# A change to a kernel

A Trainium2 kernel in raw Bass. Each change is traced through the code before it is run; then its result is given, and at the end why.

## The inputs

From the reference program:

~~~python
kernel_name = 'mk_sandwich_d1_jaxref_r8_2447eb'
_drawn_inputs = setup_inputs
def setup_inputs(seed: int=0):
    np.random.seed(seed)
    _w = jnp.asarray
    def _L0_attn_setup():
        import jax, jax.numpy as jnp
        import numpy as np
        EMBED_DIM = 256
        N_HEADS = 16
        HEAD_DIM = EMBED_DIM // N_HEADS
        B, T = (2, 256)
        def rope(x, pos):
            half = HEAD_DIM // 2
            freqs = 10000.0 ** (-jnp.arange(half, dtype=jnp.float32) / half)
            theta = pos[:, None].astype(jnp.float32) * freqs[None, :]
            sin = jnp.sin(theta)[None, None, :, :]
            cos = jnp.cos(theta)[None, None, :, :]
            x1 = x[..., 0::2]
            x2 = x[..., 1::2]
            return jnp.concatenate([x1 * cos - x2 * sin, x1 * sin + x2 * cos], axis=-1)
        key = jax.random.key(seed)
        k1, k2, k3, k4, k5 = jax.random.split(key, 5)
        bound_qkv = 1.0 / np.sqrt(EMBED_DIM)
        return {'x': jax.random.normal(k1, (B, T, EMBED_DIM), dtype=jnp.float32), 'w_qkv': jax.random.uniform(k2, (3 * EMBED_DIM, EMBED_DIM), minval=-bound_qkv, maxval=bound_qkv), 'b_qkv': jax.random.uniform(k3, (3 * EMBED_DIM,), minval=-bound_qkv, maxval=bound_qkv), 'w_out': jax.random.uniform(k4, (EMBED_DIM, EMBED_DIM), minval=-bound_qkv, maxval=bound_qkv), 'b_out': jax.random.uniform(k5, (EMBED_DIM,), minval=-bound_qkv, maxval=bound_qkv)}
    _L0_attn_in = _L0_attn_setup()
    def _L0_ffn_setup():
        import jax, jax.numpy as jnp
        import numpy as np
        B, S, D, H = (4, 256, 256, 1024)
        def fwht(x):
            orig_shape = x.shape
            n = orig_shape[-1]
            x = x.reshape(-1, n)
            h = 1
            while h < n:
                xb = x.reshape(-1, n // (2 * h), 2, h)
                a = xb[:, :, 0, :]
                b = xb[:, :, 1, :]
                x = jnp.stack([a + b, a - b], axis=2).reshape(-1, n)
                h *= 2
            scale = jnp.asarray(1.0 / np.sqrt(n), dtype=x.dtype)
            return (x * scale).reshape(orig_shape)
        key = jax.random.key(seed)
        kx, k1, k2, k3 = jax.random.split(key, 4)
        x = jax.random.normal(kx, (B, S, D), dtype=jnp.float32)
        W1 = jax.random.normal(k1, (H, D), dtype=jnp.float32) * (1.0 / np.sqrt(D))
        W2 = jax.random.normal(k2, (D, H), dtype=jnp.float32) * (1.0 / np.sqrt(H))
        W3 = jax.random.normal(k3, (H, D), dtype=jnp.float32) * (1.0 / np.sqrt(D))
        return {'x': x, 'W1': W1, 'W2': W2, 'W3': W3}
    _L0_ffn_in = _L0_ffn_setup()
    _d = {'L0_attn_x': _L0_attn_in['x'], 'L0_attn_w_qkv': _L0_attn_in['w_qkv'], 'L0_attn_b_qkv': _L0_attn_in['b_qkv'], 'L0_attn_w_out': _L0_attn_in['w_out'], 'L0_attn_b_out': _L0_attn_in['b_out'], 'L0_ffn_W1': _L0_ffn_in['W1'], 'L0_ffn_W2': _L0_ffn_in['W2'], 'L0_ffn_W3': _L0_ffn_in['W3']}
    _x0 = _d['L0_attn_x']
    _d['L0_attn_x'] = jax.random.normal(jax.random.fold_in(jax.random.key(seed), 1), (4, 512, 256), dtype=_x0.dtype)
    del _x0
    return _d
def setup_inputs(seed=0):
    import zlib
    import numpy as np
    out = dict(_drawn_inputs(seed))
    spreads = {}
    factors = {}
    for name, (base, spread) in spreads.items():
        noise = np.random.default_rng([zlib.crc32(name.encode()), seed]).standard_normal(out[name].shape)
        drawn = base * np.exp(spread * noise) if base else spread * noise
        out[name] = jnp.asarray(drawn.astype(out[name].dtype))
    for name, factor in factors.items():
        out[name] = (out[name] * factor).astype(out[name].dtype)
    return out
~~~

## The kernel

This version passes the check below. Parts that the changes do not touch are left out, as marked.

~~~python
from contextlib import ExitStack
import concourse.bass as bass
from concourse import mybir
F32 = mybir.dt.float32
F32R = mybir.dt.float32r
BF16 = mybir.dt.bfloat16
ALU = mybir.AluOpType
ACT = mybir.ActivationFunctionType
AX = mybir.AxisListType
BATCHES, TOKENS, DIM, HIDDEN, HEADS = 4, 512, 256, 1024, 16
HEAD = DIM // HEADS
P = 128
TILES = TOKENS // P
CH = DIM // P
HCH = HIDDEN // P
PAIRS = HEADS // 2
GROUPS = HEADS // 4
HALF = HEAD // 2
EPS = 1e-5
X_BANK = [0, 1, 2, 5]
H_BANK = [5, 3, 5, 3]
N_BANK = [5, 7, 5, 7]
Y_BANK = [6, 4]
# ... lines 24 to 48 stand in the diff
FIRST_MIX = "e0 c0 q0 e1 c1 q1 r0 q2 t0 r1 e2 c2 q3 t1 e3 c3 r2 t2 r3 t3".split()
MIX_LAST = """o0 o1 d0 d1 n0 n1 l0 l1 o2 d2 y0 s0 n2 o3 y1 l2 d3 s1 n3 y2 v0 l3 y3 s2 s3 v1 R0 R1 w0 R2 R3 w1 N0
    N1 N2 N3 H0 L0 H1 L1 H2 L2 H3 L3 u0 u1 u2 u3""".split()
def feed_forward_steps(units_after):
    steps, units = [], iter(range(N_UNITS if units_after else 0))
    early = 0
    def some(n):
        nonlocal early
        for _ in range(n):
            steps.append(("unit", next(units), 0))
            early += 1
# ... lines 60 to 72 left out
            steps.append(("gate", a, 0))
    rest = [("unit", n, 0) for n in units]
    z = [("z", 0, 0), ("z", 0, 1), ("ln_z", 0, 0), ("z", 0, 2), ("z", 0, 3), ("ln_z", 0, 1)]
# ... lines 76 to 90 stand in the diff
         "z0": range(2), "z1": range(2, 4)}
LN_STEPS = {n: 2 * len(r) + 1 for n, r in NORMS.items()}
def layer_kernel(nc, x, w_qkv, b_qkv, w_out, b_out, w1, w3, w2, rope, hadamard, eye, mask, selector, out):
    ctx = ExitStack()
    with ctx:
        def sb(name, shape, dt=F32):
            return ctx.enter_context(nc.sbuf_tensor(name, shape, dt))
        def sem(name):
            return ctx.enter_context(nc.semaphore(name))
        wqkv_s = sb("wqkv_s", [P, 2, CH, 3 * DIM], F32R)
        wo_s = sb("wo_s", [P, 2, CH, DIM], F32R)
        w1_s = sb("w1_s", [P, 2, CH, HIDDEN], F32R)
        w3_s = sb("w3_s", [P, 2, CH, HIDDEN], F32R)
        w2_s = sb("w2_s", [P, 2, HCH, DIM], F32R)
        bias_s = sb("bias_s", [P, 4 * DIM], F32R)
        sixty_fourth = sb("sixty_fourth", [P, P], F32R)
        rope_t = sb("rope_t", [P, TILES, 2, 2 * HALF])
        ident = sb("ident", [P, P])
# ... lines 109 to 116 stand in the diff
            sb(name, [P, words])
            def place(tensor, shape, dt=F32, word=0):
                words_used = 1
                for n in shape[1:]:
                    words_used *= n
                assert word + words_used // (2 if dt == BF16 else 1) <= words
                return nc.alloc_sbuf_tensor_at(tensor, shape, dt, offset=start + 4 * word)
            return place
        place = arena("attend_arena", PROBS * P_COLS)
        probs = place("probs", [P, PROBS, P_COLS])
        qk_s = place("qk_s", [P, 2, 4, TOKENS], F32R)
        qk_b = place("qk_b", [P, 2, 512], word=4096)
        rot = place("rot", [P, 2, 512], word=5120)
        rot_s = place("rot_s", [P, 512], word=6144)[:, :]
        gate = place("gate", [P, 2, TOKENS], word=6656)
        hid_s = place("hid_s", [P, 2, 2, TOKENS], F32R, word=7680)
        raw_bias = place("raw_bias", [P, 4 * DIM], word=9216)[:, :]
        bias_h = place("bias_h", [P, 4 * DIM], F32R, word=10240)[:, :]
        raw_wqkv = place("raw_wqkv", [P, CH * 3 * DIM], word=6656)[:, :]
        raw_wo = place("raw_wo", [P, CH * DIM], word=8192)[:, :]
# ... lines 137 to 144 stand in the diff
        o_t = sb("o_t", [P, GROUPS, TOKENS])
        xa = sb("xa", [P, TILES, DIM])
        xy = sb("xy", [P, 2, TILES, DIM])
# ... lines 148 to 155 stand in the diff
        minus_half = sb("minus_half", [P, TILES])
        spare = sb("spare", [P, 1])
        rstd = {n: sb("rstd_" + n, [P, TILES]) for n in ("x", "y", "h", "z")}
        shift = {n: sb("shift_" + n, [P, TILES]) for n in ("x", "y", "h", "z")}
        scratch = nc.dram_tensor("qk_scratch", [2, 2 * DIM, TOKENS], F32, kind="Internal").ap()
        q_words, k_words = q_t[:, :, :].bitcast(F32), k_t[:, :, :].bitcast(F32)
# ... lines 162 to 173 stand in the diff
        S = {n: sem("s_" + n) for n in names}
        block = ctx.enter_context(nc.Block())
        def bank(n, cols=512):
            return ps[:, n, 0:cols]
        def triple(eng, o, lhs, rhs, first, last, skip=False):
            for n, (i, j) in enumerate(((0, 0), (0, 1), (1, 0))):
                ins = eng.matmul(o, lhs(i), rhs(j), start=first and n == 0, stop=last and n == 2,
                                 skip_group_check=skip)
            return ins
        @block.sync
        def _(sp):
            def load_x(b):
                xv = x[bass.ds(b * TOKENS, TOKENS), :].rearrange("(t p) d -> p t d", p=P)
                sp.dma_start(xa[:, :, :], xv).then_inc(S["x_in"], 16)
            def load_xr(b):
                xv = x[bass.ds(b * TOKENS, TOKENS), :].rearrange("(t p) d -> p t d", p=P)
                sp.dma_start(xr, xv).then_inc(S["xr_in"], 16)
            def pack_qk(b, early_send):
                def halves(half):
                    return slice(half * TOKENS // 2, (half + 1) * TOKENS // 2)
                def send(half):
                    for s, done in ((0, "qk_h"), (1, "qk_l")):
                        sp.wait_ge(S[done], b * TILES + (half + 1) * TILES // 2)
                        sp.dma_start(scratch[s, :, halves(half)].rearrange("(c p) t -> p c t", p=P),
                                     qk_s[:, s, :, halves(half)].bitcast(F32))\
                          .then_inc(S["scratch_in" if half == 0 else "scratch_in_late"], 16)
# ... lines 200 to 220 stand in the diff
                else:
                    fetch_q(0)
# ... lines 223 to 225 left out
            def store(b):
                for half in range(2):
                    tiles = slice(2 * half, 2 * half + 2)
# ... lines 229 to 235 stand in the diff
            sp.dma_start(ident[:, :], eye).then_inc(S["eye_in"], 16)
            sp.dma_start(raw_bias[:, 0:3 * DIM], b_qkv.partition_broadcast(P)).then_inc(S["bias_in"], 16)
            sp.dma_start(raw_bias[:, 3 * DIM:], b_out.partition_broadcast(P)).then_inc(S["bias_in"], 16)
            sp.dma_start(had, hadamard).then_inc(S["const_in"], 16)
            sp.dma_start(raw_w2.rearrange("p (c n) -> p c n", c=HCH),
                         w2.rearrange("(c p) n -> p c n", p=P)).then_inc(S["w2_in"], 16)
            sp.dma_start(rope_t[:, :, :, :].rearrange("p t a b -> p t (a b)"),
                         rope.rearrange("(t p) a -> p t a", p=P)).then_inc(S["const_in"], 16)
            sp.dma_start(mask_f, mask).then_inc(S["const_in"], 16)
# ... lines 245 to 251 stand in the diff
            load_xr(0)
            pack_qk(1, EARLY_SEND[1])
            for b in range(1, BATCHES - 1):
                load_x(b + 1)
                store(b - 1)
                sp.wait_ge(S["out_sent"], b * 32)
# ... lines 258 to 260 left out
            sp.wait_ge(S["out_sent"], (BATCHES - 1) * 32)
            load_xr(BATCHES - 1)
            store(BATCHES - 1)
            sp.wait_ge(S["out_sent"], 32 * BATCHES)
        @block.tensor
        def _(pe):
            def turn_x(b, t):
                pe.wait_ge(S["norm_x"], b * TILES + t + 1)
                for c in range(CH):
                    ins = pe.transpose(ps[:, X_BANK[t], c * P:c * P + P], xa[:, t, c * P:c * P + P], ident[:, :])
                ins.then_inc(S["turned_x"], 1)
            def qkv(b, t):
# ... lines 273 to 284 left out
                for c in range(CH):
                    triple(pe, ps[:, 2, 0:DIM], lhs(c), lambda s: wqkv_s[:, s, c, 2 * DIM:3 * DIM], c == 0, False)
                pe.matmul(ps[:, 2, 0:DIM], sixty_fourth[:, :], bias_s[:, 2 * DIM:3 * DIM], start=False, stop=True)\
                  .then_inc(S["v_done"], 1)
            def turn_qk(b, t):
                pe.wait_ge(S["rotated"], b * TILES + t + 1)
                if t >= 1:
                    pe.wait_ge(S["qk_l"], b * TILES + t)
                for c in range(4):
# ... lines 294 to 334 stand in the diff
                    if g == 0:
                        pe.wait_ge(S["norm_z"], b * TILES + TILES)
                    pe.wait_ge(S["masked"], b * HEADS + 4 * g + 4)
                    if g >= 2:
                        pe.wait_ge(S["o_copied"], b * GROUPS + g - 1)
                for j in range(4):
                    h = 4 * g + j
                    ins = pe.matmul(ps[32 * j:32 * j + 32, 6 + g % 2, kt * P:TOKENS], v_t[:, kt, h, :],
                                    probs[:, h % PROBS, KEY_COL[kt]:KEY_COL[kt] + TOKENS - kt * P],
                                    start=(kt == 0), stop=(kt == TILES - 1), skip_group_check=True)
# ... lines 345 to 355 stand in the diff
                        pe.wait_ge(S["exp_done"], b * HEADS + HEADS)
                        for t in range(TILES):
# ... lines 358 to 360 left out
            def turn_o(b, t):
# ... lines 362 to 365 left out
                for g in range(GROUPS):
                    ins = pe.transpose(ps[:, 3 + t % 2, g * P:g * P + P], o_t[:, g, t * P:t * P + P], ident[:, :])
                ins.then_inc(S["turned_o"], 1)
            def turn_n(b, t):
# ... lines 370 to 372 left out
                for c in range(CH):
                    ins = pe.transpose(ps[:, N_BANK[t], c * P:c * P + P], y[:, t, c * P:c * P + P], ident[:, :])
                ins.then_inc(S["turned_n"], 1)
            def out_product(b, t):
# ... lines 377 to 383 left out
                pe.matmul(o, sixty_fourth[:, :], bias_s[:, 3 * DIM:4 * DIM], start=False, stop=t % 2 == 1,
                          skip_group_check=True).then_inc(S["y_done"], 1)
            def turn_h(b, t):
# ... lines 387 to 389 left out
                for c in range(CH):
                    ins = pe.transpose(ps[:, H_BANK[t], c * P:c * P + P], y[:, t, c * P:c * P + P], ident[:, :])
                ins.then_inc(S["turned_h"], 1)
# ... lines 393 to 409 left out
            def up(b, a, i):
                half, n = i // 2, i % 2
                if a == 0 and n == 0:
                    pe.wait_ge(S["xt2_l"], b * TILES + 2 * half + 2)
# ... lines 414 to 416 left out
                for k in range(CH):
                    ins = triple(pe, ps[:, 2 * (a % 2) + n, c], lambda s: w[:, s, k, a * P:a * P + P],
                                 lambda s: xt2[:, s, k, c], k == 0 and half == 0, k == CH - 1 and half == 1, skip=True)
                if i == 3:
                    ins.then_inc(S["up_done"], 1)
            def down(b, a, t):
                if t == 0:
                    pe.wait_ge(S["hid_l"], b * HCH + a + 1)
                ins = triple(pe, ps[:, 6 + t // 2, (t % 2) * DIM:(t % 2) * DIM + DIM],
                             lambda s: hid_s[:, a % 2, s, t * P:t * P + P], lambda s: w2_s[:, s, a, :],
                             a == 0 and t % 2 == 0, a == HCH - 1 and t % 2 == 1, skip=True)
                if a == HCH - 1 and t == TILES // 2 - 1:
                    ins.then_inc(S["down_half"], 1)
                if t == TILES - 1:
                    ins.then_inc(S["down_done"], 1)
# ... lines 432 to 439 left out
            def transform(c):
                for i in range(HCH):
                    sign = bin(i & c).count("1") % 2
                    for s in range(2):
                        ins = pe.matmul(ps[:, c // 2, (c % 2) * DIM:(c % 2) * DIM + DIM], had_s[:, sign, :],
                                        w2_s[:, s, i, :], start=(c % 2 == 0 and i == 0 and s == 0),
                                        stop=(c % 2 == 1 and i == HCH - 1 and s == 1), skip_group_check=True)
                ins.then_inc(S["transformed"], 1)
# ... lines 448 to 450 left out
            pe.wait_ge(S["split_l"], 1)
            pe.wait_ge(S["bias_h"], 2)
            pe.wait_ge(S["bias_l"], 1)
            mix(-1, FIRST_MIX)
            pe.wait_ge(S["had_made"], 2)
            pe.wait_ge(S["w2_l"], 1)
            pe.wait_ge(S["v_copied"], TILES)
            for c in range(HCH):
# ... lines 459 to 470 stand in the diff
            for b in range(BATCHES - 1):
                attend(b, True)
                mix(b, MIX)
# ... lines 474 to 478 left out
        def _(act):
            def high(b, t, turned, src, dst, done):
                act.wait_ge(S[turned], b * TILES + t + 1)
                act.activation(dst, src, ACT.Copy).then_inc(S[done], 1)
# ... lines 483 to 488 left out
            def copy_qkv(b, t):
# ... lines 490 to 493 left out
                act.activation(qk_b[:, t % 2, :], bank(t % 2), ACT.Copy).then_inc(S["qk_copied"], 1)
                act.wait_ge(S["v_done"], b * TILES + t + 1)
                act.activation(v_t[:, t, :, 0:HEAD], ps[:, 2, 0:DIM].rearrange("p (h d) -> p h d", h=HEADS), ACT.Copy)\
                   .then_inc(S["v_copied"], 1)
            def exps(b, h):
                if h >= PROBS:
                    act.wait_ge(S["pv_done"], b * GROUPS + (h - PROBS) // 4 + 1)
                act.wait_ge(S["st_done"], b * HEADS + h + 1)
                src = ps[:, 3 * (h % 2):3 * (h % 2) + 3, :].rearrange("p a n -> p (a n)")[:, 0:P_COLS]
# ... lines 503 to 508 left out
            def hid_high(b, a):
                act.wait_ge(S["hidden"], b * HCH + a + 1)
                if a >= 2:
# ... lines 512 to 529 stand in the diff
                    if m[0] == "q":
                        copy_qkv(b + 1, t)
                    elif m[0] == "r":
                        qk_high(b + 1, t)
                    elif m[0] == "n":
                        high(b, t, "turned_n", two(ps[:, N_BANK[t], 0:DIM]), xt2[:, 0, :, t * P:t * P + P], "on_h")
                    elif m == "N0":
                        act.activation(spare[:, :], minus_half[:, 0:1], ACT.Silu)
                    elif m[0] == "H":
                        high(b, t, "turned_h", two(ps[:, H_BANK[t], 0:DIM]), xt2[:, 0, :, t * P:t * P + P], "xt2_h")
                    elif m == "u3":
                        silu(b, 0)
            def feed_forward(b, steps):
                for kind, n, i in steps:
                    if kind == "up" and i == 3:
                        silu(b, n)
                    elif kind == "gate":
                        hid_high(b, n)
                        if n == HCH - 1:
                            act.activation(spare[:, :], minus_half[:, 0:1], ACT.Exp)
                    elif kind == "unit":
                        score_unit(b + 1, n, UNIT_BANKS)
# ... lines 552 to 562 stand in the diff
            act.activation(bias_h, raw_bias, ACT.Copy).then_inc(S["bias_h"], 1)
            act.activation(bias_s[0:P // 2, :], raw_bias[0:P // 2, :], ACT.Copy)
            act.wait_ge(S["eye_in"], 16)
            act.activation(sixty_fourth[:, :], ident[:, :], ACT.Identity, scale=0.0, bias=2.0 / P).then_inc(S["bias_h"], 1)
# ... lines 567 to 569 left out
            act.activation(w2_s[:, 0, :, :].rearrange("p c n -> p (c n)"), raw_w2, ACT.Copy).then_inc(S["w2_h"], 1)
            mix(-1, FIRST_MIX)
            act.wait_ge(S["w_in"], 48)
# ... lines 573 to 582 stand in the diff
                                   ps[:, 0:4, :].rearrange("p a n -> p (a n)"), ACT.Copy, scale=W2_SCALE)\
                       .then_inc(S["transformed_h"], 1)
            def iteration(b, order, steps):
                for h in range(HEADS):
                    exps(b, h)
                if order is MIX:
                    for t in range(TILES):
                        xt_high(b + 1, t)
                mix(b, order)
# ... lines 592 to 597 left out
        def _(pool):
            def root(b, which):
# ... lines 600 to 607 left out
                if which[0] == "z":
                    pool.wait_ge(S["ln_" + which], 2 * b + 1)
                    pool.tensor_tensor(s, s, shift["y"][:, tiles], ALU.add).then_inc(S["ln_" + which], 1)
            def rope_products(b, t):
# ... lines 612 to 617 left out
                for e in range(2):
                    ins = pool.tensor_tensor(o[:, :, e, :], src[:, :, 1 - e, :],
                                             tab[:, 1, e, :].unsqueeze(1).broadcast_to([P, 2 * HEADS, HALF]), ALU.mult)
                ins.then_inc(S["roped_s"], 1)
            def hid_low(b, a):
                pool.wait_ge(S["hid_h"], b * HCH + a + 1)
# ... lines 624 to 634 stand in the diff
                head = probs[:, h % PROBS, :]
                v = bass.AP(tensor=head.tensor, offset=head.offset, ap=[head.ap[0], [512, 3], [1, P]])
# ... lines 637 to 639 left out
                pool.affine_select(out=v, in_=v, compare_op=ALU.is_ge, fill=0.0, base=0,
                                   pattern=[[1, P]], channel_multiplier=-1).then_inc(S["masked"], 1)
            def iteration(b, order, steps):
                for h in range(HEADS):
# ... lines 644 to 649 stand in the diff
                    elif m[0] in "vw":
                        root(b, {"v": "y", "w": "h"}[m[0]] + m[1])
                for kind, n, i in steps:
                    if kind == "gate":
                        hid_low(b, n)
                    elif kind == "unit":
                        max_low(b + 1, n)
                    elif kind == "ln_z":
# ... lines 658 to 664 stand in the diff
                if m[0] == "e":
                    rope_products(0, int(m[1]))
            for n, (w, raw) in enumerate(((wo_s, raw_wo), (w3_s, raw_w3))):
                pool.wait_ge(S["split_h"], n + 3)
                pool.tensor_tensor(w[:, 1, :, :].rearrange("p c n -> p (c n)"), raw,
                                   w[:, 0, :, :].rearrange("p c n -> p (c n)").bitcast(F32), ALU.subtract)\
                    .then_inc(S["split_l"], 1)
            for n in range(N_UNITS):
                max_low(0, n)
            for b in range(BATCHES - 1):
                iteration(b, MIX, STEPS)
            iteration(BATCHES - 1, MIX_LAST, STEPS_LAST)
        @block.vector
        def _(dve):
            def tile_stats(which, t, src):
                dve.bn_stats(stats[which][:, t - NORMS[which][0], :], src).then_inc(S["var_" + which], 1)
            def variance(b, which):
                done, tiles, steps = S["var_" + which], len(NORMS[which]), LN_STEPS[which]
                for n in range(tiles):
                    dve.wait_ge(done, b * steps + n + 1)
                    dve.bn_aggr(mv[which][:, n, :], stats[which][:, n, :]).then_inc(done, 1)
                dve.wait_ge(done, b * steps + 2 * tiles)
                dve.tensor_scalar(mv[which][:, :, 1], mv[which][:, :, 1], EPS, None, ALU.add).then_inc(done, 1)
            def low(b, t, ready, src, h, dst, done):
                dve.wait_ge(S[ready], b * TILES + t + 1)
                dve.tensor_tensor(dst, src, h.bitcast(F32), ALU.subtract).then_inc(S[done], 1)
# ... lines 691 to 695 left out
            def qk_low(b, t):
                c = slice(t * P, t * P + P)
                low(b, t, "qk_h", two(ps[:, 7, :]), qk_s[:, 0, :, c], qk_s[:, 1, :, c], "qk_l")
            def rope_cos(b, t):
                dve.wait_ge(S["qk_copied"], b * TILES + t + 1)
                if t >= 2:
                    dve.wait_ge(S["turned_qk"], b * TILES + t - 1)
                dve.tensor_tensor(rot[:, t % 2, :].rearrange("p (h e) -> p h e", e=HEAD),
                                  qk_b[:, t % 2, :].rearrange("p (h e) -> p h e", e=HEAD),
                                  rope_t[:, t, 0, :].unsqueeze(1).broadcast_to([P, 2 * HEADS, HEAD]), ALU.mult)\
                   .then_inc(S["roped_c"], 1)
            def rotate(b, t):
                dve.wait_ge(S["roped_s"], b * TILES + t + 1)
# ... lines 709 to 727 stand in the diff
                dve.tensor_copy(o_t[:, g, :], bank(6 + g % 2)).then_inc(S["o_copied"], 1)
            def norm_x(b):
                dve.wait_ge(S["ln_x"], b + 1)
                for t in range(TILES):
                    dve.tensor_scalar(xa[:, t, :], xa[:, t, :], rstd["x"][:, t:t + 1], shift["x"][:, t:t + 1],
                                      ALU.mult, ALU.subtract).then_inc(S["norm_x"], 1)
            def sums(b, t):
# ... lines 735 to 737 left out
                src = ps[:, 3 + t % 2, :].rearrange("p (h d) -> p h d", h=HEADS)
                dve.reciprocal(recip[:, t % 2, :], src[:, :, HEAD]).then_inc(S["recips"], 1)
# ... lines 740 to 747 left out
            def mix(b, order):
                for m in order:
# ... lines 750 to 772 left out
                    elif m[0] == "R":
                        dve.wait_ge(S["ln_y%d" % (t // 2)], b + 1)
                        dve.scalar_tensor_tensor(out=xr[:, t, :], in0=projected(t), scalar=rstd["y"][:, t:t + 1],
                                                 in1=xr[:, t, :], op0=ALU.mult, op1=ALU.add).then_inc(S["resid"], 1)
# ... lines 777 to 779 left out
                    elif m[0] == "N":
                        dve.wait_ge(S["ln_h%d" % (t // 2)], b + 1)
                        dve.tensor_scalar(y[:, t, :], xr[:, t, :], rstd["h"][:, t:t + 1], shift["h"][:, t:t + 1],
                                          ALU.mult, ALU.subtract).then_inc(S["norm_h"], 1)
                    elif m[0] == "L":
                        low(b, t, "xt2_h", two(ps[:, H_BANK[t], 0:DIM]), xt2[:, 0, :, c], xt2[:, 1, :, c], "xt2_l")
            def feed_forward(b, steps):
                for kind, n, i in steps:
# ... lines 788 to 801 left out
                    elif kind == "norm_z":
                        dve.wait_ge(S["ln_z%d" % (i // 2)], 2 * b + 2)
                        dve.scalar_tensor_tensor(out=y[:, i, :], in0=ps[:, 6 + i // 2, (i % 2) * DIM:(i % 2) * DIM + DIM],
                                                 scalar=rstd["z"][:, i:i + 1], in1=xr[:, i, :],
                                                 op0=ALU.mult, op1=ALU.add).then_inc(S["norm_z"], 1)
# ... lines 807 to 815 left out
            def iteration(b, order, steps):
# ... lines 817 to 819 left out
                if order is MIX:
# ... lines 821 to 823 left out
                if order is MIX:
# ... lines 825 to 827 left out
                mix(b, order)
                feed_forward(b, steps)
            def split(w, raw, n):
                dve.wait_ge(S["split_h"], n)
# ... lines 832 to 838 stand in the diff
            norm_x(0)
            dve.wait_ge(S["bias_h"], 1)
            for t in range(TILES):
                xt_low(0, t)
            dve.tensor_tensor(bias_s[P // 2:P, :], raw_bias[P // 2:P, :], bias_h[P // 2:P, :].bitcast(F32), ALU.subtract)\
               .then_inc(S["bias_l"], 1)
            dve.wait_ge(S["const_in"], 48)
            dve.tensor_copy(had_s[:, 0, :], had).then_inc(S["had_made"], 1)
            dve.tensor_scalar(had_s[:, 1, :], had, -1.0, None, ALU.mult).then_inc(S["had_made"], 1)
            dve.wait_ge(S["w2_h"], 1)
            dve.tensor_tensor(w2_s[:, 1, :, :].rearrange("p c n -> p (c n)"), raw_w2,
                              w2_s[:, 0, :, :].rearrange("p c n -> p (c n)").bitcast(F32), ALU.subtract)\
               .then_inc(S["w2_l"], 1)
            mix(-1, FIRST_MIX)
            dve.tensor_copy(ident_r[:, :], ident[:, :]).then_inc(S["eyes_made"], 1)
            dve.memset(mask_row[:, 0:TOKENS - P], 0.0).then_inc(S["mask_made"], 1)
            dve.tensor_copy(mask_row[:, TOKENS - P:], mask_f).then_inc(S["mask_made"], 1)
            dve.wait_ge(S["mask_made"], 2)
            split(w1_s, raw_w1, 2)
            for n in range(N_UNITS):
                score_unit(0, n, FIRST_UNIT_BANKS)
                if n == FIRST_W2_PARTS[1]:
                    dve.wait_ge(S["transformed_h"], 1)
                    dve.scalar_tensor_tensor(out=w2_s[:, 1, :, :].rearrange("p c n -> p (c n)"),
                                             in0=ps[:, 0:4, :].rearrange("p a n -> p (a n)"), scalar=W2_SCALE,
                                             in1=w2_s[:, 0, :, :].rearrange("p c n -> p (c n)").bitcast(F32),
                                             op0=ALU.mult, op1=ALU.subtract).then_inc(S["transformed_l"], 1)
# ... lines 866 to 868 left out
def kernel(**inputs):
# ... lines 870 to 874 left out
    order = np.arange(3 * DIM).reshape(3, HEADS, HALF, 2)
    order = np.concatenate([order[:2].transpose(0, 1, 3, 2).reshape(-1), order[2].reshape(-1)])
# ... lines 877 to 882 left out
    sel = np.zeros((2, HEADS, HEADS), np.float32)
# ... lines 884 to 905 left out
~~~

## The check

Each version is built for the chip and then run in the instruction-level simulator with its race detector on. The run must end, and the outputs must be finite and agree with the reference within bounds. A version can fail by a data race, a semaphore race, a deadlock, NaN or inf, wrong values, a read of memory that it has not written, or a refusal by the build. The simulator fills memory that was never written with NaN and refuses most reads of bytes that still belong to an earlier tile.

## Change 1, to the kernel above

~~~diff
--- before.py
+++ after.py
@@ -24,25 +24,28 @@
 PV_LAG = 6
 SCALE = HEAD ** -0.5
 W2_SCALE = HIDDEN ** -0.5
-QK_ROWS = 3 * 2 * HEAD
-MAX_ROWS = 2 * HEADS
+BLOCK = 4 * HEAD
+MAX_AT = 2 * HEAD
+Q_SLOTS = ((0, 0), (1, 0), (3, 1))
+K_SLOTS = ((0, 0), (1, 1), (3, 0))
+FETCHED = 16 * 2 * (len(Q_SLOTS) + len(K_SLOTS))
 KEY_COL = [0, 512, 1024, 896]
 P_COLS = 1280
 UNITS = []
 for _qt in range(TILES):
     _n = TILES // (_qt + 1)
-    UNITS += [("scores", _qt, list(range(h, h + _n))) for h in range(0, HEADS, _n)]
+    UNITS += [("scores", _qt, list(range(a, a + _n))) for a in range(0, PAIRS, _n)]
 N_SCORES = len(UNITS)
 for _qt in range(TILES):
     _last = max(i for i, u in enumerate(UNITS) if u[0] == "scores" and u[1] == _qt)
-    UNITS.insert(min(_last + 5, len(UNITS)), ("turn", _qt, []))
+    UNITS.insert(min(_last + 3, len(UNITS)), ("turn", _qt, []))
 N_UNITS = len(UNITS)
 SCORE_NO = [sum(u[0] == "scores" for u in UNITS[:n]) for n in range(N_UNITS)]
 def unit_banks(early):
-    banks = [4 + n % 2 for n in range(min(early, N_UNITS))]
-    order = [0, 1, 2, 3, 4, 5]
-    banks += [order[n % 6] for n in range(N_UNITS - len(banks))]
-    return banks[:-1] + [5]
+    banks = [4 for n in range(min(early, N_UNITS))]
+    order = [0, 2, 4]
+    banks += [order[n % 3] for n in range(N_UNITS - len(banks))]
+    return banks[:-1] + [4]
 MIX = """o0 o1 d0 d1 n0 n1 q0 l0 l1 e0 c0 o2 d2 y0 o3 s0 n2 y1 l2 d3 s1 n3 y2 v0 l3 q1 r0 y3 s2 s3 e1 c1 t0
     v1 e2 c2 q2 R0 r1 R1 w0 R2 R3 t1 q3 w1 r2 e3 c3 N0 N1 N2 t2 r3 N3 t3 H0 L0 H1 L1 H2 L2 H3 L3 u0 u1
     u2 u3""".split()
@@ -76,15 +79,14 @@
     for half in range(2):
         z += [(kind, 0, 2 * half + t) for kind in ("norm_z", "final") for t in range(2)]
     return steps + rest + z, early
-UNITS_AFTER = [(0, 0, 0), (3, 2, 0), (1, 3, 0), (4, 1, 0), (4, 0, 0), (4, 5, 0), (5, 6, 0), (4, 2, 0), (0, 0, 3)]
+UNITS_AFTER = [(0, 0, 0), (2, 1, 0), (2, 1, 0), (2, 1, 0), (2, 1, 0), (2, 1, 0), (2, 2, 0), (2, 2, 0), (0, 0, 1)]
 STEPS, EARLY_UNITS = feed_forward_steps(UNITS_AFTER)
 STEPS_LAST, _ = feed_forward_steps(None)
 UNIT_BANKS = unit_banks(EARLY_UNITS)
-FIRST_UNIT_BANKS = [4 + n % 4 for n in range(N_UNITS - 1)] + [5]
+FIRST_UNIT_BANKS = [4 + 2 * (n % 2) for n in range(N_UNITS - 1)] + [4]
 PROBS = 10
-FIRST_SELECTOR = [None, 0, 2, 9]
-FIRST_TRANSFORM = [-1, -1, -1, -1, -1, 4, 8, 13]
-FIRST_W2_PARTS = [14, 19]
+FIRST_TRANSFORM = [-1, -1, -1, -1, -1, 2, 4, 7]
+FIRST_W2_PARTS = [8, 11]
 ROOT_AFTER = 5
 EARLY_SEND = (False, False)
 NORMS = {"x": range(4), "y0": range(2), "y1": range(2, 4), "h0": range(2), "h1": range(2, 4),
@@ -109,8 +111,10 @@
         ident_r = sb("ident_r", [P, P], F32R)
         mask_row = sb("mask_row", [P, TOKENS], BF16)
         q_t = sb("q_t", [P, PAIRS, TOKENS], F32R)
-        k_t = sb("k_t", [P, HEADS, TOKENS], F32R)
-        xt = q_t[:, 0:4, :].rearrange("p (s c) t -> p s c t", s=2)
+        k_t = sb("k_t", [P, PAIRS, TOKENS], F32R)
+        xt = sb("xt", [P, 2, CH, TOKENS], F32R)
+        sel = sb("sel", [P, PAIRS])
+        masked_scores = sb("masked_scores", [P, 2, 2, TOKENS], BF16)
         v_t = sb("v_t", [P, TILES, HEADS, 2 * HEAD])
         def arena(name, words):
             start = nc.sbuf_base
@@ -137,8 +141,6 @@
         had = place("had", [P, P], word=11264)[:, :]
         had_s = place("had_s", [P, 2, P], F32R, word=11264 + P)
         mask_f = place("mask_f", [P, P], word=11264 + 3 * P)[:, :]
-        sel = place("sel", [P, HEADS], word=11264 + 4 * P)[:, :]
-        masked_scores = place("masked_scores", [P, 2, TOKENS], BF16, word=11264 + 4 * P + HEADS)
         place = arena("turned_arena", 2 * CH * TOKENS)
         xt2 = place("xt2", [P, 2, CH, TOKENS], F32R)
         raw_w1 = place("raw_w1", [P, CH * HIDDEN])[:, :]
@@ -148,8 +150,8 @@
         xr, y = xy[:, 0, :, :], xy[:, 1, :, :]
         raw_w2 = o_t[:, :, :].rearrange("p a b -> p (a b)")
         raw_w3 = xy[:, :, :, :].rearrange("p a b c -> p (a b c)")
-        maxima = sb("maxima", [P, 2, HEADS])
-        max_s = sb("max_s", [P, 2, 2, HEADS], F32R)
+        maxima = sb("maxima", [P, 2, 2, PAIRS])
+        max_s = sb("max_s", [P, 2, 2, MAX_AT], F32R)
         recip = sb("recip", [P, 2, HEADS])
         stats = {n: sb("stats_" + n, [P, len(r), 6]) for n, r in NORMS.items()}
         mv = {n: sb("mv_" + n, [P, len(r), 2]) for n, r in NORMS.items()}
@@ -162,12 +164,12 @@
         ps = ctx.enter_context(nc.psum_tensor("ps", [P, 8, 512], F32))
         names = """x_in w_qkv_in eye_in selector_in bias_in const_in w2_in w_in xr_in
             scratch_in scratch_in_late qk_in qk_in_late out_sent
-            split_h split_l w2_h w2_l made_sel zeroed eyes_made half_made mask_made bias_h bias_l had_made
+            split_h split_l w2_h w2_l made_sel zeroed_even zeroed_odd eyes_made half_made mask_made bias_h bias_l had_made
             transformed transformed_h transformed_l ones_made
             var_x var_y0 var_y1 var_h0 var_h1 var_z0 var_z1 ln_x ln_y0 ln_y1 ln_h0 ln_h1 ln_z0 ln_z1
             root_x root_y0 root_y1 root_h0 root_h1 root_z0 root_z1
             norm_x turned_x xt_h xt_l qk_done v_done qk_copied v_copied roped_c roped_s rotated
-            turned_qk qk_h qk_l cutting scored maxed max_h max_l max_turned rows_in
+            turned_qk qk_h qk_l cutting scored maxed max_h max_l max_turned rows_even rows_odd rows_zeroed pad_zeroed
             st_done exp_done masked pv_done o_copied
             turned_o recips normed turned_n on_h on_l y_done resid norm_h turned_h xt2_h xt2_l
             up_done silu_done hidden hid_h hid_l down_half down_done norm_z final""".split()
@@ -200,21 +202,22 @@
                 def fetch_k(half):
                     c = halves(half)
                     sp.wait_ge(S["scratch_in" if half == 0 else "scratch_in_late"], b * 32 + 32)
-                    for j, ks in enumerate((0, 1, 0)):
+                    for slot, ks in K_SLOTS:
                         kp = scratch[ks, DIM:2 * DIM, c].rearrange("(a e p) t -> e p a t", e=2, p=HEAD)
                         for e in range(2):
-                            dst = k_words[32 * j + HEAD * e:32 * j + HEAD * e + HEAD, :, c]
-                            sp.dma_start(dst.rearrange("p (a e) t -> p e a t", e=2)[:, e, :, :], kp[e])\
+                            row = BLOCK * e + HEAD * slot
+                            sp.dma_start(k_words[row:row + HEAD, :, c], kp[e])\
                               .then_inc(S["qk_in" if half == 0 else "qk_in_late"], 16)
                 def fetch_q(half):
                     c = halves(half)
-                    for j, qs in enumerate((0, 0, 1)):
-                        sp.dma_start(q_words[32 * j:32 * j + 32, :, c],
-                                     scratch[qs, 0:DIM, c].rearrange("(a p) t -> p a t", p=32))\
-                          .then_inc(S["qk_in" if half == 0 else "qk_in_late"], 16)
+                    for slot, qs in Q_SLOTS:
+                        qp = scratch[qs, 0:DIM, c].rearrange("(a e p) t -> e p a t", e=2, p=HEAD)
+                        for e in range(2):
+                            row = BLOCK * e + HEAD * slot
+                            sp.dma_start(q_words[row:row + HEAD, :, c], qp[e])\
+                              .then_inc(S["qk_in" if half == 0 else "qk_in_late"], 16)
                 send(0)
                 fetch_k(0)
-                sp.wait_ge(S["v_done"], b * TILES + TILES)
                 if early_send:
                     send(1)
                     fetch_q(0)
@@ -229,7 +232,11 @@
                     sp.wait_ge(S["final"], b * TILES + 2 * half + 2)
                     ov = out[bass.ds(b * TOKENS + half * (TOKENS // 2), TOKENS // 2), :].rearrange("(t p) d -> p t d", p=P)
                     sp.dma_start(ov, y[:, tiles, :]).then_inc(S["out_sent"], 16)
-            sp.dma_start(sel[QK_ROWS:P, :], selector).then_inc(S["selector_in"], 16)
+            for e in range(2):
+                for half in range(2):
+                    row = BLOCK * e + MAX_AT + PAIRS * half
+                    sp.dma_start(sel[row:row + PAIRS, :], selector[HEADS * half:HEADS * half + PAIRS, 0:PAIRS])\
+                      .then_inc(S["selector_in"], 16)
             load_x(0)
             sp.dma_start(raw_wqkv.rearrange("p (c n) -> p c n", c=CH),
                          w_qkv.rearrange("(c p) n -> p c n", p=P)).then_inc(S["w_qkv_in"], 16)
@@ -245,7 +252,6 @@
             for w, raw in ((w_out, raw_wo), (w1, raw_w1), (w3, raw_w3)):
                 sp.dma_start(raw.rearrange("p (c n) -> p c n", c=CH), w.rearrange("(c p) n -> p c n", p=P))\
                   .then_inc(S["w_in"], 16)
-            sp.wait_ge(S["zeroed"], 2)
             pack_qk(0, EARLY_SEND[0])
             load_x(1)
             sp.wait_ge(S["split_l"], 4)
@@ -294,41 +300,46 @@
                     ins = pe.transpose(ps[:, 7, c * P:c * P + P], rot[:, t % 2, c * P:c * P + P], ident[:, :])
                 ins.then_inc(S["turned_qk"], 1)
             def score_unit(b, n, banks):
-                kind, qt, heads = UNITS[n]
+                kind, qt, pairs = UNITS[n]
                 before = [i for i in range(n) if banks[i] == banks[n]]
                 if n == 0:
-                    pe.wait_ge(S["qk_in"], (b + 1) * 144)
+                    pe.wait_ge(S["qk_in"], (b + 1) * FETCHED)
+                    if b:
+                        pe.wait_ge(S["rows_zeroed"], 2 * b)
                     pe.wait_ge(S["qk_l"], b * TILES + TILES)
-                if kind == "scores" and qt == TILES // 2 and heads[0] == 0:
-                    pe.wait_ge(S["qk_in_late"], (b + 1) * 144)
+                if kind == "scores" and qt == TILES // 2 and pairs[0] == 0:
+                    pe.wait_ge(S["qk_in_late"], (b + 1) * FETCHED)
                 if before:
                     if UNITS[before[-1]][0] == "turn":
-                        pe.wait_ge(S["rows_in"], 2 * (b * TILES + UNITS[before[-1]][1] + 1))
+                        pe.wait_ge(S["rows_even"], 2 * (b * TILES + UNITS[before[-1]][1] + 1))
+                        pe.wait_ge(S["rows_odd"], 2 * (b * TILES + UNITS[before[-1]][1] + 1))
                     else:
                         pe.wait_ge(S["maxed"], b * N_SCORES + SCORE_NO[before[-1]] + 1)
                 else:
                     if banks[n] < 4:
                         pe.wait_ge(S["hidden"], b * HCH)
-                o = ps[:, banks[n], :]
                 if kind == "turn":
                     pe.wait_ge(S["max_l"], b * TILES + qt + 1)
-                    pe.transpose(o[0:MAX_ROWS, 0:P].bitcast(F32R), max_s[:, qt % 2, :, :].rearrange("p s h -> p (s h)"),
+                    pe.transpose(ps[0:BLOCK, banks[n], 0:P].bitcast(F32R), max_s[:, qt % 2, :, :].rearrange("p e r -> p (e r)"),
                                  ident_r[:, :]).then_inc(S["max_turned"], 1)
                     return
                 keys = (qt + 1) * P
-                for i, h in enumerate(heads):
-                    ins = pe.matmul(o[:, i * keys:(i + 1) * keys], q_t[0:QK_ROWS, h // 2, qt * P:qt * P + P],
-                                    k_t[0:QK_ROWS, h, 0:keys], start=(i == 0), stop=(i == len(heads) - 1),
-                                    skip_group_check=True)
+                for i, a in enumerate(pairs):
+                    for e in range(2):
+                        rows = slice(BLOCK * e, BLOCK * e + BLOCK)
+                        ins = pe.matmul(ps[:, banks[n] + e, i * keys:(i + 1) * keys], q_t[rows, a, qt * P:qt * P + P],
+                                        k_t[rows, a, 0:keys], start=(i == 0), stop=(i == len(pairs) - 1),
+                                        skip_group_check=True)
                 ins.then_inc(S["scored"], 1)
             def score_t(b, h):
+                rows = slice(BLOCK * (h % 2), BLOCK * (h % 2) + BLOCK)
                 if h >= 2:
                     pe.wait_ge(S["exp_done"], b * HEADS + h - 1)
                 for kt in range(TILES):
                     col = 3 * (h % 2) * 512 + KEY_COL[kt]
                     n = TOKENS - kt * P
-                    ins = pe.matmul(ps[:, col // 512, col % 512:col % 512 + n], k_t[:, h, kt * P:kt * P + P],
-                                    q_t[:, h // 2, kt * P:TOKENS], start=(kt != 3), stop=(kt != 1), skip_group_check=True)
+                    ins = pe.matmul(ps[:, col // 512, col % 512:col % 512 + n], k_t[rows, h // 2, kt * P:kt * P + P],
+                                    q_t[rows, h // 2, kt * P:TOKENS], start=(kt != 3), stop=(kt != 1), skip_group_check=True)
                 ins.then_inc(S["st_done"], 1)
             def values(b, g, kt):
                 if kt == 0:
@@ -345,11 +356,13 @@
                 if kt == TILES - 1:
                     ins.then_inc(S["pv_done"], 1)
             def attend(b, ahead):
-                pe.wait_ge(S["rows_in"], 2 * (b + 1) * TILES - 1)
                 pe.wait_ge(S["maxed"], (b + 1) * N_SCORES)
                 for h in range(HEADS + PV_LAG):
+                    if h == 0:
+                        pe.wait_ge(S["rows_even"], 2 * (b + 1) * TILES - 1)
                     if h == 1:
-                        pe.wait_ge(S["rows_in"], 2 * (b + 1) * TILES)
+                        pe.wait_ge(S["rows_even"], 2 * (b + 1) * TILES)
+                        pe.wait_ge(S["rows_odd"], 2 * (b + 1) * TILES)
                     if h < HEADS:
                         score_t(b, h)
                     if h == HEADS + 1 and ahead:
@@ -459,12 +472,15 @@
                 if FIRST_TRANSFORM[c] < 0:
                     transform(c)
             pe.wait_ge(S["eyes_made"], 1)
+            pe.wait_ge(S["zeroed_even"], 1)
+            pe.wait_ge(S["zeroed_odd"], 1)
+            pe.wait_ge(S["pad_zeroed"], 1)
+            pe.wait_ge(S["made_sel"], 4)
             for n in range(N_UNITS):
                 score_unit(0, n, FIRST_UNIT_BANKS)
                 for c in range(HCH):
                     if FIRST_TRANSFORM[c] == n:
                         transform(c)
-            pe.wait_ge(S["made_sel"], 4)
             pe.wait_ge(S["ones_made"], 1)
             pe.wait_ge(S["split_l"], 4)
             pe.wait_ge(S["transformed_l"], 1)
@@ -512,18 +528,21 @@
                     act.wait_ge(S["down_done"], b * HCH + a - 1)
                 act.activation(hid_s[:, a % 2, 0, :], gate[:, a % 2, :], ACT.Copy).then_inc(S["hid_h"], 1)
             def score_unit(b, n, banks):
-                kind, qt, heads = UNITS[n]
+                kind, qt, pairs = UNITS[n]
                 if kind == "turn":
                     act.wait_ge(S["max_turned"], b * TILES + qt + 1)
-                    for first, pairs in ((0, 1), (1, PAIRS - 1)):
-                        act.activation(q_t[QK_ROWS:P, first:first + pairs, qt * P:qt * P + P],
-                                       ps[0:MAX_ROWS, banks[n], 0:P].unsqueeze(1).broadcast_to([MAX_ROWS, pairs, P]),
-                                       ACT.Copy).then_inc(S["rows_in"], 1)
-                elif heads[-1] == HEADS - 1:
+                    for first, count in ((0, 1), (1, PAIRS - 1)):
+                        for e, done in ((0, "rows_even"), (1, "rows_odd")):
+                            if e == 0 or qt < TILES - 1:
+                                row = BLOCK * e + MAX_AT
+                                act.activation(q_t[row:row + 2 * PAIRS, first:first + count, qt * P:qt * P + P],
+                                               ps[MAX_AT * e:MAX_AT * e + 2 * PAIRS, banks[n], 0:P].unsqueeze(1)
+                                               .broadcast_to([2 * PAIRS, count, P]), ACT.Copy).then_inc(S[done], 1)
+                elif pairs[-1] == PAIRS - 1:
                     act.wait_ge(S["maxed"], b * N_SCORES + SCORE_NO[n] + 1)
                     if qt >= 2:
                         act.wait_ge(S["max_turned"], b * TILES + qt - 1)
-                    act.activation(max_s[:, qt % 2, 0, :], maxima[:, qt % 2, :], ACT.Copy).then_inc(S["max_h"], 1)
+                    act.activation(max_s[:, qt % 2, :, 0:PAIRS], maxima[:, qt % 2, :, :], ACT.Copy).then_inc(S["max_h"], 1)
             def mix(b, order):
                 for m in order:
                     t = int(m[1]) if m[1:].isdigit() else 0
@@ -552,11 +571,13 @@
             def split(w, raw):
                 act.activation(w[:, 0, :, :].rearrange("p c n -> p (c n)"), raw, ACT.Copy).then_inc(S["split_h"], 1)
             def select(n):
-                h = slice(4 * n, 4 * n + 4)
-                act.activation(k_t[QK_ROWS:P, h, :], sel[QK_ROWS:P, h].unsqueeze(2).broadcast_to([MAX_ROWS, 4, TOKENS]),
+                rows = slice(BLOCK * (n % 2) + MAX_AT, BLOCK * (n % 2) + MAX_AT + 2 * PAIRS)
+                a = slice(4 * (n // 2), 4 * (n // 2) + 4)
+                act.activation(k_t[rows, a, :], sel[rows, a].unsqueeze(2).broadcast_to([2 * PAIRS, 4, TOKENS]),
                                ACT.Copy).then_inc(S["made_sel"], 1)
-            act.wait_ge(S["selector_in"], 16)
+            act.wait_ge(S["selector_in"], 64)
             select(0)
+            select(1)
             act.wait_ge(S["w_qkv_in"], 16)
             split(wqkv_s, raw_wqkv)
             act.wait_ge(S["bias_in"], 32)
@@ -573,10 +594,10 @@
             split(w1_s, raw_w1)
             split(wo_s, raw_wo)
             split(w3_s, raw_w3)
+            select(2)
+            select(3)
             for n in range(N_UNITS):
                 score_unit(0, n, FIRST_UNIT_BANKS)
-                if n in FIRST_SELECTOR:
-                    select(FIRST_SELECTOR.index(n))
                 if n == FIRST_W2_PARTS[0]:
                     act.wait_ge(S["transformed"], HCH)
                     act.activation(w2_s[:, 0, :, :].rearrange("p c n -> p (c n)"),
@@ -624,11 +645,18 @@
                 pool.tensor_tensor(hid_s[:, a % 2, 1, :], gate[:, a % 2, :], hid_s[:, a % 2, 0, :].bitcast(F32),
                                    ALU.subtract).then_inc(S["hid_l"], 1)
             def max_low(b, n):
-                kind, qt, heads = UNITS[n]
-                if kind == "scores" and heads[-1] == HEADS - 1:
+                kind, qt, pairs = UNITS[n]
+                if kind == "scores" and pairs[-1] == PAIRS - 1:
                     pool.wait_ge(S["max_h"], b * TILES + qt + 1)
-                    pool.tensor_tensor(max_s[:, qt % 2, 1, :], maxima[:, qt % 2, :], max_s[:, qt % 2, 0, :].bitcast(F32),
-                                       ALU.subtract).then_inc(S["max_l"], 1)
+                    pool.tensor_tensor(max_s[:, qt % 2, :, PAIRS:2 * PAIRS], maxima[:, qt % 2, :, :],
+                                       max_s[:, qt % 2, :, 0:PAIRS].bitcast(F32), ALU.subtract).then_inc(S["max_l"], 1)
+            def zero_rows(b):
+                pool.wait_ge(S["st_done"], (b + 1) * HEADS)
+                pool.wait_ge(S["masked"], (b + 1) * HEADS)
+                for e in range(2):
+                    row = BLOCK * e + MAX_AT
+                    pool.memset(q_t[row:row + 2 * PAIRS, :, :].bitcast(F32), 0.0).then_inc(S["rows_zeroed"], 1)
+                    pool.wait_ge(S["rows_zeroed"], 2 * b + e + 1)
             def cut(b, h):
                 pool.wait_ge(S["exp_done"], b * HEADS + h + 1)
                 pool.sem_inc(S["cutting"], 1)
@@ -644,6 +672,8 @@
                     cut(b, h)
                     if h == ROOT_AFTER and order is MIX:
                         root(b + 1, "x")
+                if order is MIX:
+                    zero_rows(b)
                 for m in order:
                     if m[0] == "e":
                         rope_products(b + 1, int(m[1]))
@@ -658,7 +688,10 @@
                         root(b, "z%d" % i)
             pool.memset(minus_half[:, :], -0.5).then_inc(S["half_made"], 1)
             pool.wait_ge(S["half_made"], 1)
-            pool.memset(k_t[0:QK_ROWS, 0:HEADS // 2, :].bitcast(F32), 0.0).then_inc(S["zeroed"], 1)
+            pool.memset(max_s[:, :, :, :].bitcast(F32), 0.0).then_inc(S["pad_zeroed"], 1)
+            pool.wait_ge(S["pad_zeroed"], 1)
+            pool.memset(q_t[MAX_AT:MAX_AT + 2 * PAIRS, :, :].bitcast(F32), 0.0).then_inc(S["zeroed_even"], 1)
+            pool.wait_ge(S["zeroed_even"], 1)
             root(0, "x")
             pool.wait_ge(S["const_in"], 48)
             for m in FIRST_MIX:
@@ -709,19 +742,28 @@
                 dve.wait_ge(S["roped_c"], b * TILES + t + 1)
                 dve.tensor_tensor(rot[:, t % 2, :], rot[:, t % 2, :], rot_s, ALU.add).then_inc(S["rotated"], 1)
             def score_unit(b, n, banks):
-                kind, qt, heads = UNITS[n]
+                kind, qt, pairs = UNITS[n]
                 if kind == "turn":
+                    if qt == TILES - 1:
+                        dve.wait_ge(S["max_turned"], b * TILES + qt + 1)
+                        row = BLOCK + MAX_AT
+                        for first, count in ((0, 1), (1, PAIRS - 1)):
+                            dve.tensor_copy(q_t[row:row + 2 * PAIRS, first:first + count, qt * P:qt * P + P],
+                                            ps[MAX_AT:MAX_AT + 2 * PAIRS, banks[n], 0:P].unsqueeze(1)
+                                            .broadcast_to([2 * PAIRS, count, P])).then_inc(S["rows_odd"], 1)
                     return
                 dve.wait_ge(S["scored"], b * N_SCORES + SCORE_NO[n] + 1)
-                if qt >= 2 and heads[0] == 0:
+                if qt >= 2 and pairs[0] == 0:
                     dve.wait_ge(S["max_l"], b * TILES + qt - 1)
                 keys = (qt + 1) * P
                 if SCORE_NO[n] >= 2:
                     dve.wait_ge(S["maxed"], b * N_SCORES + SCORE_NO[n] - 1)
-                for i, h in enumerate(heads):
-                    ins = dve.tensor_tensor_reduce(masked_scores[:, SCORE_NO[n] % 2, i * keys:(i + 1) * keys], ps[:, banks[n], i * keys:(i + 1) * keys],
-                                                   mask_row[:, TOKENS - keys:], 1.0, -3e38, ALU.add, ALU.max,
-                                                   maxima[:, qt % 2, h:h + 1])
+                for e in range(2):
+                    for i, a in enumerate(pairs):
+                        c = slice(i * keys, (i + 1) * keys)
+                        ins = dve.tensor_tensor_reduce(masked_scores[:, SCORE_NO[n] % 2, e, c], ps[:, banks[n] + e, c],
+                                                       mask_row[:, TOKENS - keys:], 1.0, -3e38, ALU.add, ALU.max,
+                                                       maxima[:, qt % 2, e, a:a + 1])
                 ins.then_inc(S["maxed"], 1)
             def copy_o(b, g):
                 dve.wait_ge(S["pv_done"], b * GROUPS + g + 1)
@@ -832,7 +874,7 @@
                 dve.tensor_tensor(w[:, 1, :, :].rearrange("p c n -> p (c n)"), raw,
                                   w[:, 0, :, :].rearrange("p c n -> p (c n)").bitcast(F32), ALU.subtract)\
                    .then_inc(S["split_l"], 1)
-            dve.memset(k_t[0:QK_ROWS, HEADS // 2:HEADS, :].bitcast(F32), 0.0).then_inc(S["zeroed"], 1)
+            dve.memset(q_t[BLOCK + MAX_AT:BLOCK + MAX_AT + 2 * PAIRS, :, :].bitcast(F32), 0.0).then_inc(S["zeroed_odd"], 1)
             dve.memset(v_t[:, :, :, HEAD:2 * HEAD], 1.0).then_inc(S["ones_made"], 1)
             layer_x(0)
             split(wqkv_s, raw_wqkv, 1)
~~~

### Trace

1. Hunks in order.
- Constants: `BLOCK` = 64, `MAX_AT` = 32, slots, `FETCHED` = 16·2·6 = 192. Units now cover pairs, with bank pairs.
- `UNITS_AFTER`, `FIRST_UNIT_BANKS`, transform and w2 positions.
- Buffers: `k_t` halves, `xt`, `sel` and `masked_scores` get their own space, and `maxima`/`max_s` are reshaped.
- Semaphores: `rows_even`, `rows_odd`, `rows_zeroed`, `pad_zeroed`, `zeroed_even`, `zeroed_odd`. `rows_in` and `zeroed` go.
- SP: fetches by slot, `v_done` and `zeroed` waits removed, four selector DMAs.
- PE: K=64 matmuls at rows 0 and 64, and new waits.
- ACT: row copies and `select`. Pool: `zero_rows`, memsets. DVE: odd rows of turn 3, the max loops, one memset.

2. Unit list by hand. Scores number 2+4+8+8 = 22. Turns are inserted at 4, 9, 18 and 25, so `N_UNITS` = 26. `UNITS_AFTER` sums to 0+3+3+3+3+3+4+4+1 = 24, leaving 2 for `rest`. Columns per bank are 4·128, 2·256, 384 and 512, all at most 512.

3. Row layout. Block e holds rows 64e+0..15, +16..31, +48..63 for data and +32..47 for maxima. Q holds (h,h,l) and K holds (h,l,h), giving hh, hl and lh. `(a e p) t -> e p a t` gives [16, 8, 256], matching `q_words[row:row + HEAD, :, c]`. Head h = 2a+e agrees with `h // 2` and `h % 2` in `score_t`.

4. Are all 128 rows of `k_t` written before PE reads? Data rows come from 6 DMAs per half. Rows 32..47 and 96..111 come from `select(0..3)`, where n%2 picks the block and n//2 picks pairs 0-3 or 4-7. PE waits `made_sel` 4 before unit 0. The source `sel` needs 4·16 = 64 on `selector_in`, and ACT waits 64. Each row a and a+8 takes selector column a. This is covered.

5. Are the maxima rows of `q_t` zero when raw scores are formed? In batch 0, Pool clears 32..47 and DVE clears 96..111, and PE waits both. Later, `zero_rows(b)` waits `st_done` (b+1)·16, after the last reader. PE waits `rows_zeroed` 2b at n == 0: two for batch 1, six for batch 3. Pool cannot exceed that early, since the next increment needs that batch's `st_done`. ACT/DVE row writes precede the memset through the h == 0/1 waits in `attend`.

6. Fetch count: 3 slots × 2 e for k and for q is 12 DMAs, 192. `n == 0` waits (b+1)·192. The late fetch calls lie partly in omitted lines. The printed helpers increment 96 each.

7. Removed `v_done` wait: it kept `fetch_q` off `xt`, which lay in `q_t`. `xt = sb("xt", ...)` is now separate. Does a fetch for b+1 overwrite rows that attend b still reads? The fetch waits on scratch DMAs. Those wait `qk_h` and `qk_l` of b+1, which need `turned_qk`, issued by PE after `attend(b)`; matmuls complete in program order. Ordered. The removed `zeroed` wait protected memsets of `k_t` data rows, which no longer exist; the new memsets touch only rows no DMA writes.

8. Transpose of `max_s`: [128, 64] gives 64 rows, with even maxima at 0..15 and odd at 32..47. Pads 16..31 and 48..63 are cleared once by Pool; PE waits `pad_zeroed` 1. ACT's first write there follows `scored` and then `maxed`, hence follows that wait. ACT writes columns 0..7 and Pool 8..15, both within live columns.

9. PSUM banks. A unit writes bank n with e=0 and n+1 with e=1. These are different row tiles, and the Trainium skill's PSUM page forbids two row tiles only in one bank at a time. The banks differ. `scored` is on the last e=1 matmul, and the tensor-engine page has matmuls finish in program order, so the e=0 bank is complete. Reuse waits `maxed`, which follows reads of both banks.

10. First units alternate 4/5 and 6/7. Bank 7 was read by `qk_low`, and PE waits `qk_l` at n == 0. Unit 6 follows turn 0 in bank 4 and waits 2 on both row semaphores. ACT gives two each for qt 0. Unit 11 follows turn 1 and waits 4; unit 20 follows turn 2 and waits 6. Turn 3 at n = 25 uses bank 4 and waits for unit 24.

11. Turn 3: ACT reads `ps[0:16, 4]` while DVE reads `ps[32:48, 4]`. Is this a collision? They are quadrants 0 and 1 of one bank, which may be accessed together. The next PE write to bank 4 is `score_t` h = 1, after `rows_even` and `rows_odd` reach 8(b+1). Head 0 uses banks 0..2 and row block 0 pair 0, and waits `rows_even` 8(b+1)−1, the first piece.

12. `rows_odd` has two incrementing engines. Can DVE's turn 3 increments meet the wait for turn 2? DVE needs `max_turned` from turn 3, which PE issues after the bank reuse wait for turn 2. In the later schedule the early units all use bank 4, so unit 19 makes that wait. Increments cannot mix.

13. In later batches, if all 24 are counted early, unit 24 takes bank 0/1 with no `before`. It then waits `hidden` b·8, which frees banks 0-3. The counting lines are partly omitted, but the `before` rule also covers any other split. Units start after the projections in 4 and the transposes in 5 were consumed: unit 0 is behind `up`'s `xt2_l` wait.

14. Deadlock. PE unit n needs `maxed` of an earlier unit. ACT waits `maxed` of the same n. Turns at 4, 9, 18 and 25 follow last scores 1, 6, 15 and 24. DVE at qt 2 waits `max_l` for qt 0, earlier. The final transform follows unit 7, ACT waits at 8, DVE at 11, and PE does not depend on them backwards. `select(2)` and `select(3)` wait for no PE unit. No cycle appears.

15. `masked_scores` alternates by `SCORE_NO % 2`, each with separate e halves, and waits for `SCORE_NO`−2 to finish. `maxima` is [128, 2, 2, 8], same bytes.

16. Operands: start partitions are 0, 32, 64 and 96, with 16 or 64 rows. Pool touches SBUF only. Matmuls with K=64 start at 0 or 64. The 4-byte transpose keeps its type. Space: −16 KiB `k_t`, +8 KiB `xt`, +4 KiB `masked_scores`, under 1 KiB otherwise, so it shrinks.

17. No fault was found. The riskiest access is the split read of bank 4 at turn 3 with the shared `rows_odd`, closed by the different quadrants and by `pe.wait_ge(S["rows_odd"], 2 * (b + 1) * TILES)`. Residual doubt lies in omitted lines and the builder's view of the half-height F32R matmuls. The forecast is a pass.

Verdict before the run: it passes the check (chance of passing: 84 in 100).

### Result

The version passed the check. It also gave the right result on a Trainium2 chip.

## Why change 1 passed

A near version failed with a semaphore race:

~~~text
SemaphoreRace: Pool (I-4037) waits for semaphore $119 s_zeroed >= 1, which can be met by DVE (I-4594) (incremented it to 1) and also by Pool (I-4035) (incremented it to 2): on hardware the wait may pass after either.
~~~

From that version to this one (the hunks that bear on the fault; 2 others are left out):

~~~diff
--- before.py
+++ after.py
@@ -165,10 +165,10 @@
         names = """x_in w_qkv_in eye_in selector_in bias_in const_in w2_in w_in xr_in
             scratch_in scratch_in_late qk_in qk_in_late out_sent
-            split_h split_l w2_h w2_l made_sel zeroed eyes_made half_made mask_made bias_h bias_l had_made
+            split_h split_l w2_h w2_l made_sel zeroed_even zeroed_odd eyes_made half_made mask_made bias_h bias_l had_made
             transformed transformed_h transformed_l ones_made
             var_x var_y0 var_y1 var_h0 var_h1 var_z0 var_z1 ln_x ln_y0 ln_y1 ln_h0 ln_h1 ln_z0 ln_z1
             root_x root_y0 root_y1 root_h0 root_h1 root_z0 root_z1
             norm_x turned_x xt_h xt_l qk_done v_done qk_copied v_copied roped_c roped_s rotated
-            turned_qk qk_h qk_l cutting scored maxed max_h max_l max_turned rows_even rows_odd rows_zeroed
+            turned_qk qk_h qk_l cutting scored maxed max_h max_l max_turned rows_even rows_odd rows_zeroed pad_zeroed
             st_done exp_done masked pv_done o_copied
             turned_o recips normed turned_n on_h on_l y_done resid norm_h turned_h xt2_h xt2_l
@@ -470,5 +473,7 @@
                     transform(c)
             pe.wait_ge(S["eyes_made"], 1)
-            pe.wait_ge(S["zeroed"], 3)
+            pe.wait_ge(S["zeroed_even"], 1)
+            pe.wait_ge(S["zeroed_odd"], 1)
+            pe.wait_ge(S["pad_zeroed"], 1)
             pe.wait_ge(S["made_sel"], 4)
             for n in range(N_UNITS):
@@ -682,7 +689,8 @@
             pool.memset(minus_half[:, :], -0.5).then_inc(S["half_made"], 1)
             pool.wait_ge(S["half_made"], 1)
-            pool.memset(max_s[:, :, :, :].bitcast(F32), 0.0).then_inc(S["zeroed"], 1)
-            pool.wait_ge(S["zeroed"], 1)
-            pool.memset(q_t[MAX_AT:MAX_AT + 2 * PAIRS, :, :].bitcast(F32), 0.0).then_inc(S["zeroed"], 1)
+            pool.memset(max_s[:, :, :, :].bitcast(F32), 0.0).then_inc(S["pad_zeroed"], 1)
+            pool.wait_ge(S["pad_zeroed"], 1)
+            pool.memset(q_t[MAX_AT:MAX_AT + 2 * PAIRS, :, :].bitcast(F32), 0.0).then_inc(S["zeroed_even"], 1)
+            pool.wait_ge(S["zeroed_even"], 1)
             root(0, "x")
             pool.wait_ge(S["const_in"], 48)
@@ -867,5 +875,5 @@
                                   w[:, 0, :, :].rearrange("p c n -> p (c n)").bitcast(F32), ALU.subtract)\
                    .then_inc(S["split_l"], 1)
-            dve.memset(q_t[BLOCK + MAX_AT:BLOCK + MAX_AT + 2 * PAIRS, :, :].bitcast(F32), 0.0).then_inc(S["zeroed"], 1)
+            dve.memset(q_t[BLOCK + MAX_AT:BLOCK + MAX_AT + 2 * PAIRS, :, :].bitcast(F32), 0.0).then_inc(S["zeroed_odd"], 1)
             dve.memset(v_t[:, :, :, HEAD:2 * HEAD], 1.0).then_inc(S["ones_made"], 1)
             layer_x(0)
~~~

The easiest place to break is the startup clearing, which two unordered engines share. Pool clears `max_s` and the even maxima rows of `q_t`; DVE clears the odd rows. In the near version all three memsets incremented `zeroed`, and Pool waited `pool.wait_ge(S["zeroed"], 1)` after its first. The message says DVE could raise the count to 1 and Pool to 2, so the wait did not identify Pool's own memset.

In this version each memset has its own semaphore. `pool.wait_ge(S["pad_zeroed"], 1)` can be met only by the `max_s` memset, and `pool.wait_ge(S["zeroed_even"], 1)` only by the even-row memset. DVE increments only `zeroed_odd`. PE waits for all three at 1 before unit 0, so it starts with zero padding and zero maxima rows. The old PE wait of 3 was already a full count; the ambiguous one was Pool's wait of 1.

The message shows the rule broken: an increment that a wait does not count, but that can meet it in place of one that it counts, must be ordered after that wait or after the increments that it counted. `rows_odd` still has two writers, ACT and DVE. There PE's reuse wait for turn 2 precedes turn 3's transpose, and DVE increments only after `max_turned`. The near run shows nothing about the other edits, such as the `masked` wait in `zero_rows`.

The trace in hindsight. The forecast was right. Step 5 carries the startup case, with "Pool clears 32..47 and DVE clears 96..111, and PE waits both", and step 8 adds `pad_zeroed` 1. Neither asks whether a Pool wait could be met by DVE, which was the near version's fault; the separate names close it. Step 12 did put that question to `rows_odd` and closed it correctly. Steps 6 and 13 rested partly on left-out lines, for the late fetch calls and the early count. The pass settles step 17's doubts about the omitted lines and the builder's acceptance of the 64-row F32R matmuls; the chip's right result agrees.

To carry over. When a change adds startup memsets on two unordered engines, list every increment of each semaphore and check that each increment that a partial-count wait does not count is ordered after that wait or after the increments that it counted; separate semaphores for the memsets leave no such increment here.
